# A change to a kernel

A Trainium2 kernel in Tile for eight cores. Each change is traced through the code before it is run; then its result is given, and at the end why.

## The inputs

From the reference program:

~~~python
kernel_name = 'mk_prb_d1_jaxref_r4_431418'
~~~

The reference program's inputs, by name, type and shape, before any split over the cores:

~~~text
L0_attn_hidden_states: bfloat16 [8, 512, 512]
L0_attn_w_q: bfloat16 [512, 512]
L0_attn_w_kv: bfloat16 [64, 512]
L0_attn_w_proj: bfloat16 [512, 512]
L0_attn_b_proj: bfloat16 [512]
L0_ffn_gate_w: bfloat16 [32, 512]
L0_ffn_gate_bias: bfloat16 [32]
L0_ffn_fc1_w: bfloat16 [256, 512]
L0_ffn_fc2_w: bfloat16 [512, 256]
L0_ffn_w1: bfloat16 [32, 256, 256]
L0_ffn_w2: bfloat16 [32, 256, 256]
L0_ffn_shared_up_w: bfloat16 [1024, 512]
L0_ffn_shared_down_w: bfloat16 [512, 1024]
~~~

## The kernel

This version passes the check below.

~~~python
import numpy as np
import ml_dtypes
import concourse.tile as tile
import concourse.bass as bass
from concourse import mybir
from concourse.dve_ops import TENSOR_MUL_SAT, TENSOR_TENSOR_REDUCE_ADD_MIN
from concourse.libnrt import (PhysicalAddress, get_dma_mask_from_physical,
                              logical_to_physical_core_id)
F32 = mybir.dt.float32
BF = mybir.dt.bfloat16
FP16 = mybir.dt.float16
U16 = mybir.dt.uint16
U32 = mybir.dt.uint32
I32 = mybir.dt.int32
AF = mybir.ActivationFunctionType
ALU = mybir.AluOpType
AX = mybir.AxisListType
NBF = ml_dtypes.bfloat16
def input_shard_spec():
    return {"L0_attn_hidden_states": (("core_a", "core_b", "hbm"), None, None)}
def _tables():
    d = 32
    inv = 1.0 / 10000.0 ** (np.arange(0, d, 2, dtype=np.float32) / d)
    t = np.arange(512, dtype=np.float32)
    fr = np.einsum("i,j->ij", t, inv)
    fr = np.concatenate([fr, fr], -1)
    sb = (np.arange(0, d, 2, dtype=np.float32) + 0.4 * d) / (1.4 * d)
    pw = (t - 256) / 128
    sc = sb[None, :] ** pw[:, None]
    sc = np.concatenate([sc, sc], -1)
    sgn = np.concatenate([-np.ones(16), np.ones(16)])[None, :]
    cq, sq = np.cos(fr) * sc, np.sin(fr) * sc * sgn
    ck, sk = np.cos(fr) / sc / 32, np.sin(fr) / sc / 32 * sgn
    tb = np.stack([cq, sq, ck, sk], 1)
    return np.ascontiguousarray(
        tb.reshape(4, 128, 4, 32).transpose(1, 0, 2, 3)).astype(np.float32)
def kernel(tc, ins, outs):
    nc = tc.nc
    x = ins["L0_attn_hidden_states"][0]
    W = {k[3:]: v for k, v in ins.items()}
    of = outs[0].rearrange("b s f -> (b s) f")
    E = mybir.EngineType
    p_ = np.arange(128)
    cb = np.zeros((128, 768), np.float32)
    cb[:, 0:128] = np.eye(128)
    cb[:, 128:256] = p_[:, None] < p_[None, :]
    cb[:, 640:768] = np.triu(np.full((128, 128), -1e30), 1)
    ch = np.zeros((128, 184), np.float16)
    ch[:, 0:16] = np.arange(16)
    ch[:, 16:48] = np.arange(32) - 32
    ch[:, 48:176] = (p_[:, None] % 16 == p_[None, :] % 16)
    ch[:, 176:184] = (p_[:, None] // 16 == np.arange(8)[None, :])
    tb_ = _tables().reshape(128, 512).astype(NBF)
    c16_d = nc.inline_tensor(np.concatenate([cb.astype(NBF).view(np.uint16), tb_.view(np.uint16),
                                             ch.view(np.uint16)], 1), "c16_c")
    cf = np.zeros((128, 4 + 512), np.float32)
    cf[:, 0:4] = p_[:, None] + 128 * np.arange(4)[None, :]
    cf[:, 4:] = _tables().reshape(128, 512)
    cf_d = nc.inline_tensor(cf, "cf_c")
    with tc.sbuf_pool(name="s", bufs=1) as sp, tc.psum_pool(name="pa", bufs=1) as pa:
        def T(shape, dt, name, bufs=1, tag=None):
            return sp.tile(shape, dt, name=name, bufs=bufs, tag=tag or name)
        def PS(name, shape=(128, 512), dt=F32, tag="mm", bufs=None, pool=pa):
            bufs = bufs or {"mm": 2}.get(tag, 1)
            return pool.tile(list(shape), dt, name=name, tag=tag, bufs=bufs)
        man = tc.manual_schedule(engines={E.PE, E.Activation, E.DVE, E.SP, E.Pool})
        man.__enter__()
        def tload(dst, src):
            return nc.sync.dma_start_transpose(out=dst, in_=src)
        def loadT(name, src, cols, **kw):
            t = T([128, cols // 128, src.shape[0]], BF, name, **kw)
            tload(t[:], src)
            return t
        xs = T([128, 4, 512], BF, "xs")
        for b in range(4):
            (nc.sync if b < 2 else nc.scalar).dma_start(out=xs[:, b, :], in_=x[b * 128:(b + 1) * 128, :])
        gT = loadT("gT", W["ffn_gate_w"][:, :], 512)
        xT = loadT("xT", x, 512, tag="b4")
        cct = T([128, 1464], U16, "cct")
        nc.sync.dma_start(out=cct[:], in_=c16_d[:, :])
        cbt = cct[:, 0:768].bitcast(BF)
        tabh = cct[:, 768:1280].bitcast(BF).rearrange("p (b k d) -> p b k d", b=4, k=4)
        cht = cct[:, 1280:1464].bitcast(FP16)
        idn, tri = cbt[:, 0:128], cbt[:, 128:256]
        gbias = T([128, 32], BF, "gbias")
        nc.scalar.dma_start(out=gbias[:],
                            in_=W["ffn_gate_bias"].rearrange("(o e) -> o e", o=1).broadcast_to([128, 32]))
        ones = T([128, 128], BF, "ones")
        nc.vector.memset(ones[:], 1.0)
        warm = T([128, 1], F32, "warm")
        nc.vector.memset(warm[:], 1.0)
        epst = T([128, 2], F32, "epst")
        nc.vector.memset(epst[:, 0:1], 1e-5)
        nc.vector.memset(epst[:, 1:2], 1e-30)
        nc.scalar.preload_act_table_set("natural_log_exp_and_others")
        wkvT = loadT("wkvT", W["attn_w_kv"][:, :], 512)
        cft = T([128, 516], F32, "cft")
        nc.sync.dma_start(out=cft[:], in_=cf_d[:, :])
        tab = cft[:, 4:516].rearrange("p (b k d) -> p b k d", b=4, k=4)
        wqT = loadT("wqT", W["attn_w_q"][:, :], 512)
        fc1T = loadT("fc1T", W["ffn_fc1_w"][:, :], 512)
        upT = loadT("upT", W["ffn_shared_up_w"][:, :], 512)
        w1f = W["ffn_w1"].rearrange("e i l -> (e i) l")
        w2f = W["ffn_w2"].rearrange("e l i -> (e l) i")
        w1T = [[T([128, 2, 1024], BF, f"w1T{g}{i}") for i in range(2)] for g in range(4)]
        w2T = [[T([128, 2, 1024], BF, f"w2T{g}{i}") for i in range(2)] for g in range(4)]
        downT = T([128, 8, 512], BF, "downT", 1, "upT")
        projT = T([128, 4, 512], BF, "projT")
        fc2T = T([128, 2, 512], BF, "fc2T", 1, "fc1T")
        bpr = T([128, 512], BF, "bpr")
        def wload():
            for g in range(4):
                for i in range(2):
                    r0 = g * 2048 + i * 1024
                    yield tload(w1T[g][i][:], w1f[r0:r0 + 1024, :])
                    yield tload(w2T[g][i][:], w2f[r0:r0 + 1024, :])
                if g == 1:
                    yield nc.sync.dma_start(out=bpr[0:1, :], in_=W["attn_b_proj"].rearrange("(o e) -> o e", o=1))
                    yield tload(downT[:, 0:4, :], W["ffn_shared_down_w"][:, 0:512])
                    yield tload(downT[:, 4:8, :], W["ffn_shared_down_w"][:, 512:1024])
            yield tload(projT[:], W["attn_w_proj"][:, :])
            yield tload(fc2T[:], W["ffn_fc2_w"][:, :])
        wl = wload()
        def wnext(n):
            for _ in range(n):
                next(wl, None)
        gsc = T([128, 4, 8], F32, "gsc")
        nc.gpsimd.memset(gsc[:], -1e30)
        g2 = T([128, 4, 8], F32, "g2")
        nc.gpsimd.memset(g2[:], 3e38)
        idx = T([128, 136], U16, "idx")
        nc.gpsimd.memset(idx[:, 128:136], 0)
        swT = T([128, 512], BF, "swT")
        nc.gpsimd.memset(swT[:], 0.0)
        cidx = T([128, 4, 40], U16, "cidx")
        nc.gpsimd.memset(cidx[:], 0)
        vaug = T([128, 4, 33], BF, "vaug")
        nc.gpsimd.memset(vaug[:, :, 32:33], 1.0)
        nc.gpsimd.memset(bpr[:], 0.0)
        yg = [T([128, 516, 2], BF, f"yg{g}") for g in range(4)]
        for g in range(4):
            nc.gpsimd.memset(yg[g][:], 0.0)
        st = T([128, 4, 6], F32, "st")
        mv = T([128, 4, 2], F32, "mv")
        rs = T([128, 4], F32, "rs")
        xn = T([128, 4, 512], BF, "xn", 1, "xnon")
        xnT = T([128, 4, 512], BF, "xnT")
        for b in range(4):
            nc.vector.bn_stats(out=st[:, b, :], in_=xs[:, b, :])
            nc.vector.bn_aggr(out=mv[:, b, :], in_=st[:, b, :])
        nc.scalar.activation(rs[:], mv[:, :, 1], AF.Ln, bias=epst[:, 0:1])
        nc.scalar.activation(rs[:], rs[:], AF.Exp, scale=-0.5)
        pb1_cm = tc.psum_pool(name="pb1", bufs=1)
        pb1 = pb1_cm.__enter__()
        GA = lambda name, shape, dt=F32: PS(name, shape, dt, tag="ga", bufs=2, pool=pb1)
        pg = GA("pg", (128, 5, 32))
        for c in range(4):
            nc.tensor.matmul(pg[:, 4, :], lhsT=ones[:], rhs=gT[:, c, :], start=(c == 0), stop=False,
                             skip_group_check=True)
        for b in range(4):
            for c in range(4):
                nc.tensor.matmul(pg[:, b, :], lhsT=xT[:, c, b * 128:(b + 1) * 128], rhs=gT[:, c, :],
                                 start=False, stop=(b == 3 and c == 3), skip_group_check=True)
        bce = lambda ap: ap.unsqueeze(2).broadcast_to([128, 4, 32])
        lg = T([128, 4, 32], F32, "lg")
        gs = T([128, 32], F32, "gs")
        tmp = T([128, 4, 32], F32, "tmpg")
        sg = T([128, 4, 32], F32, "sg")
        def norm(b):
            nc.vector.tensor_scalar(xn[:, b, :], xs[:, b, :], mv[:, b, 0:1], rs[:, b:b + 1],
                                    op0=ALU.subtract, op1=ALU.mult)
            pt = PS(f"xt{b}", (128, 4, 128), BF, tag="q", bufs=2, pool=pb1)
            for c in range(4):
                nc.tensor.transpose(pt[:, c, :], xn[:, b, c * 128:(c + 1) * 128], idn)
            return pt
        nc.vector.tensor_copy(gs[:], pg[:, 4, :])
        nc.vector.tensor_tensor(tmp[:], gs[:].unsqueeze(1).broadcast_to([128, 4, 32]), bce(mv[:, :, 0]), ALU.mult)
        nc.vector.tensor_tensor(lg[:], pg[:, 0:4, :], tmp[:], ALU.subtract)
        xt = {}
        nc.vector.tensor_tensor(lg[:], lg[:], bce(rs[:]), ALU.mult)
        xt[0] = norm(0)
        xt[1] = norm(1)
        nc.scalar.activation(sg[:], lg[:], AF.Exp, scale=-1.0)
        for b in range(4):
            if b > 1:
                xt[b] = norm(b)
            nc.scalar.copy(xnT[:, :, b * 128:(b + 1) * 128], xt[b][:])
        nc.vector.tensor_scalar(sg[:], sg[:], 1.0, None, op0=ALU.add)
        nc.vector.reciprocal(sg[:], sg[:])
        sb = T([128, 4, 32], F32, "sb")
        nc.vector.tensor_tensor(sb[:], sg[:], gbias[:].unsqueeze(1).broadcast_to([128, 4, 32]), ALU.add)
        hs = T([128, 8, 512], BF, "hs")
        def up(i, tag, dve):
            p = PS(f"up{i}", tag=tag)
            for c in range(4):
                nc.tensor.matmul(p[:], lhsT=upT[:, c, i * 128:(i + 1) * 128], rhs=xnT[:, c, :],
                                 start=(c == 0), stop=(c == 3))
            nc.scalar.activation(hs[:, i, :], p[:], AF.Relu)
            if dve:
                nc.vector.tensor_tensor(hs[:, i, :], hs[:, i, :], hs[:, i, :], ALU.mult)
            else:
                nc.scalar.activation(hs[:, i, :], hs[:, i, :], AF.Square)
        pk = PS("pk", (128, 4, 64), tag="mm")
        for b in range(4):
            for c in range(4):
                nc.tensor.matmul(pk[:, b, :], lhsT=xnT[:, c, b * 128:(b + 1) * 128], rhs=wkvT[:, c, :],
                                 start=(b == 0 and c == 0), stop=(b == 3 and c == 3), skip_group_check=True)
        kf = T([128, 4, 32], F32, "kf")
        nc.scalar.copy(kf[:], pk[:, :, 0:32])
        nc.scalar.copy(vaug[:, :, 0:32], pk[:, :, 32:64])
        pq, qf = {}, {}
        def qproj(b):
            pq[b] = PS(f"pq{b}", tag="q", pool=pb1, bufs=2)
            for c in range(4):
                nc.tensor.matmul(pq[b][:], lhsT=xnT[:, c, b * 128:(b + 1) * 128], rhs=wqT[:, c, :],
                                 start=(c == 0), stop=(c == 3))
            tag = "pb" if b in (0, 3) else "pT"
            qf[b] = T([128, 16, 32], BF if b < 3 else F32, f"qf{b}", {"pb": 2, "pT": 3}[tag], tag)
            nc.scalar.copy(qf[b][:].rearrange("p h d -> p (h d)"), pq[b][:])
        qproj(0)
        qproj(3)
        t8 = T([128, 16, 8], F32, "t8")
        for i in range(16):
            nc.vector.max(t8[:, i, :], sb[:, i // 4, (i % 4) * 8:(i % 4) * 8 + 8])
        t8v = t8[:].rearrange("p (b g) k -> p b g k", b=4)
        nc.vector.tensor_tensor(gsc[:, :, 0:4], t8v[:, :, :, 0], t8v[:, :, :, 1], ALU.add)
        g8 = T([128, 4, 8], F32, "g8")
        for b in range(4):
            nc.vector.max(g8[:, b, :], gsc[:, b, :])
        nc.vector.tensor_copy(g2[:, :, 0:2], g8[:, :, 0:2])
        gm = T([128, 4, 8], F32, "gm")
        for b in range(4):
            nc.vector.match_replace(gm[:, b, :], g2[:, b, :], gsc[:, b, :], -2e30)
        sel = T([128, 4, 4], BF, "sel")
        nc.vector.tensor_scalar(sel[:], gm[:, :, 0:4], -2e30, None, op0=ALU.is_equal)
        pr = GA("pr", (128, 5, 4))
        nc.tensor.matmul(pr[:, 0:4, :], lhsT=tri, rhs=sel[:], start=True, stop=False, skip_group_check=True)
        for b in range(3):
            nc.tensor.matmul(pr[:, b + 1:4, :], lhsT=ones[:],
                             rhs=sel[:, b:b + 1, :].broadcast_to([128, 3 - b, 4]),
                             start=False, stop=False, skip_group_check=True)
        for b in range(4):
            nc.tensor.matmul(pr[:, 4, :], lhsT=ones[:], rhs=sel[:, b, :], start=False, stop=(b == 3),
                             skip_group_check=True)
        xlp = T([128, 512, 2], BF, "xlp")
        for l in range(2):
            p = PS(f"xl{l}", tag=f"y{l}")
            for c in range(4):
                nc.tensor.matmul(p[:], lhsT=fc1T[:, c, l * 128:(l + 1) * 128], rhs=xnT[:, c, :],
                                 start=(c == 0), stop=(c == 3))
            nc.scalar.copy(xlp[:, :, l], p[:])
        qkT = T([128, 4, 5, 128], BF, "qkT")
        qk = [T([128, 640], BF, f"qk{b}") for b in range(4)]
        k1 = T([128, 2, 4, 32], F32, "k1")
        pl = nc.gpsimd
        pl.tensor_tensor(k1[:, 0], kf[:], tab[:, :, 2, :], ALU.mult)
        pl.tensor_tensor(k1[:, 1, :, 0:16], kf[:, :, 16:32], tab[:, :, 3, 0:16], ALU.mult)
        pl.tensor_tensor(k1[:, 1, :, 16:32], kf[:, :, 0:16], tab[:, :, 3, 16:32], ALU.mult)
        for b in range(4):
            pl.tensor_tensor(qk[b][:, 512:640].rearrange("p (j d) -> p j d", j=4),
                             k1[:, 0, b:b + 1, :].broadcast_to([128, 4, 32]),
                             k1[:, 1, b:b + 1, :].broadcast_to([128, 4, 32]), ALU.add)
        def rotary(b, eng):
            dt, tb = (BF, tabh) if b < 3 else (F32, tab)
            q1 = T([128, 16, 32], dt, f"q1{b}", 3, "t")
            q2 = T([128, 16, 32], dt, f"q2{b}", 3, "h")
            pv = qf[b]
            bc = lambda k, lo, hi: tb[:, b, k, lo:hi].unsqueeze(1).broadcast_to([128, 16, hi - lo])
            yield eng.tensor_tensor(q1[:], pv[:], bc(0, 0, 32), ALU.mult)
            yield eng.tensor_tensor(q2[:, :, 0:16], pv[:, :, 16:32], bc(1, 0, 16), ALU.mult)
            yield eng.tensor_tensor(q2[:, :, 16:32], pv[:, :, 0:16], bc(1, 16, 32), ALU.mult)
            yield eng.tensor_tensor(qk[b][:, 0:512].rearrange("p (h d) -> p h d", d=32), q1[:], q2[:], ALU.add)
        def flip(b):
            tload(qkT[:, b], qk[b][:])
        wnext(1)
        r0 = rotary(0, nc.vector)
        for _ in r0:
            pass
        flip(0)
        wnext(2)
        for _ in rotary(3, nc.gpsimd):
            pass
        msb = T([128, 4, 32], F32, "msb")
        gneg = T([128, 4, 4], F32, "gneg")
        nc.vector.tensor_scalar(gneg[:], gm[:, :, 0:4], -2e30, -1e30, op0=ALU.not_equal, op1=ALU.mult)
        nc.vector.tensor_tensor(msb[:].rearrange("p b (g k) -> p b g k", g=4),
                                sb[:].rearrange("p b (g k) -> p b g k", g=4),
                                gneg[:].unsqueeze(3).broadcast_to([128, 4, 4, 8]), ALU.add)
        v = T([128, 4, 4], F32, "v")
        nc.vector.scalar_tensor_tensor(v[:], pr[:, 0:4, :], -512.0, sel[:], op0=ALU.add, op1=ALU.mult)
        m8 = T([128, 4, 8], F32, "m8")
        p16 = T([128, 4, 4], F32, "p16")
        c16 = T([128, 4, 4], F32, "c16")
        mk = T([128, 4, 32], F32, "mk")
        nc.vector.max(m8[:, 0, :], msb[:, 0, :])
        nc.vector.tensor_scalar(p16[:], v[:], 0.0625, -0.46875, op0=ALU.mult, op1=ALU.add)
        nc.vector.max(m8[:, 1, :], msb[:, 1, :])
        nc.vector.tensor_scalar(c16[:], p16[:], 12582912.0, -12582912.0, op0=ALU.add, op1=ALU.add)
        nc.vector.max(m8[:, 2, :], msb[:, 2, :])
        nc.vector.scalar_tensor_tensor(p16[:], c16[:], -16.0, v[:], op0=ALU.mult, op1=ALU.add)
        b16 = T([128, 16, 32], FP16, "b16", 6, "swb")
        a16 = T([128, 16, 16], FP16, "a16")
        nc.vector.tensor_tensor(b16[:], cht[:, 16:48].unsqueeze(1).broadcast_to([128, 16, 32]),
                                c16[:].rearrange("p b g -> p (b g)").unsqueeze(2).broadcast_to([128, 16, 32]),
                                ALU.is_equal)
        nc.vector.tensor_tensor(a16[:], cht[:, 0:16].unsqueeze(1).broadcast_to([128, 16, 16]),
                                p16[:].rearrange("p b g -> p (b g)").unsqueeze(2).broadcast_to([128, 16, 16]),
                                ALU.is_equal)
        nc.vector.max(m8[:, 3, :], msb[:, 3, :])
        nc.vector.tensor_tensor(a16[:].rearrange("p (b g) m -> p b (g m)", b=4),
                                a16[:].rearrange("p (b g) m -> p b (g m)", b=4),
                                cft[:, 0:4].unsqueeze(2).broadcast_to([128, 4, 64]), ALU.mult)
        for b in range(4):
            nc.vector.match_replace(mk[:, b, :], m8[:, b, :], msb[:, b, :], -2e30)
        a16r = T([128, 16, 8, 16], FP16, "a16r", 3, "pT")
        for i in (0, 8):
            nc.vector.tensor_copy(a16r[:, i:i + 8], a16[:, i:i + 8, :].unsqueeze(2).broadcast_to([128, 8, 8, 16]))
        pi = GA("pi", (128, 128))
        for b in range(4):
            for g in range(4):
                nc.tensor.matmul(pi[:, g * 32:(g + 1) * 32],
                                 lhsT=a16r[:, b * 4 + g].rearrange("p a b -> p (a b)"),
                                 rhs=b16[:, b * 4 + g, :], start=(b == 0 and g == 0), stop=(b == 3 and g == 3),
                                 skip_group_check=True)
        for i in range(2):
            up(i, "mm", False)
        cw = T([128, 4, 32], F32, "cw")
        nc.vector.scalar_tensor_tensor(cw[:], mk[:], -2e30, sg[:], op0=ALU.is_equal, op1=ALU.mult)
        ws = T([128, 4], F32, "ws")
        nc.vector.tensor_reduce(ws[:], cw[:], axis=AX.X, op=ALU.add)
        nc.vector.reciprocal(ws[:], ws[:])
        nc.vector.tensor_copy(idx[:, 0:128], pi[:])
        nc.vector.scalar_tensor_tensor(cw[:], cw[:], 2.5, bce(ws[:]), op0=ALU.mult, op1=ALU.mult)
        sw = T([128, 4, 32], BF, "sw")
        nc.scalar.activation(cw[:], cw[:], AF.Ln, bias=epst[:, 1:2])
        nc.scalar.activation(sw[:], cw[:], AF.Exp, scale=0.5)
        cnti = T([128, 4], I32, "cnti")
        nc.vector.tensor_scalar(cnti[:], pr[:, 4, :], 1.0, None, op0=ALU.max)
        xpos = T([128, 4, 4, 8], FP16, "xpos")
        nc.vector.tensor_tensor(xpos[:].rearrange("p g b j -> p b g j"),
                                cht[:, 176:184].unsqueeze(1).unsqueeze(1).broadcast_to([128, 4, 4, 8]),
                                v[:].unsqueeze(3).broadcast_to([128, 4, 4, 8]), ALU.mult)
        qproj(1)
        pw = GA("pw", (32, 4, 128), BF)
        for b in range(4):
            nc.tensor.transpose(pw[:, b, :], sw[:, b, :], idn)
        nc.vector.tensor_copy(swT[0:32, :], pw[:].rearrange("p b t -> p (b t)"))
        qproj(2)
        pc = GA("pc", (128, 128))
        nc.tensor.matmul(pc[:], lhsT=cht[:, 48:176], rhs=xpos[:].rearrange("p g b j -> p (g b j)"),
                         start=True, stop=True)
        for _ in rotary(1, nc.vector):
            pass
        flip(1)
        nc.vector.tensor_scalar(cidx[:, :, 0:32], pc[:].rearrange("p (g c) -> p g c", g=4), 512.0, None, op0=ALU.add)
        for _ in rotary(2, nc.vector):
            pass
        xg = T([128, 4, 516, 2], BF, "xg")
        def gx(g):
            nc.gpsimd.indirect_copy(out=xg[:, g].rearrange("p s l -> p (s l)").bitcast(F32),
                                    data=xlp[:].rearrange("p s l -> p (s l)").bitcast(F32),
                                    idxs=idx[:, g * 32:g * 32 + 33], i_know_this_is_slow=True)
        rw = [T([128, 2, 512], BF, f"rw{g}") for g in range(4)]
        gx(0)
        for g in range(4):
            swg = T([128, 516], BF, f"swg{g}", 4, "swg")
            nc.gpsimd.indirect_copy(out=swg[:], data=swT[:], idxs=idx[:, g * 32:g * 32 + 33],
                                    i_know_this_is_slow=True)
            for e in range(2):
                nc.sync.dma_start(out=rw[g][0:128:32, e, :], in_=swg[8 * g + e:8 * g + 8:2, 0:512])
        flip(2)
        flip(3)
        wnext(1)
        for g in range(1, 4):
            gx(g)
        swb = []
        for g in range(4):
            for a in range(4):
                t = T([128, 2, 512], BF, f"swb{g}{a}", 6, "swb")
                nc.gpsimd.partition_broadcast(t[:].rearrange("p e s -> p (e s)"),
                                              rw[g][32 * a:32 * a + 1].rearrange("p e s -> p (e s)"))
                swb.append(t)
        nc.gpsimd.tensor_tensor(warm[:], warm[:], warm[:], ALU.add)
        pb1_cm.__exit__(None, None, None)
        ps_cm = tc.psum_pool(name="pb2", bufs=1, reuse_waits="tile")
        psp = ps_cm.__enter__()
        on = T([128, 4, 512], BF, "on", 1, "xnon")
        oT = T([128, 4, 4, 128], BF, "oT", 1, "wqT")
        class Batch:
            def __init__(self, b, n):
                self.b, self.n, self.nk = b, n, 128 * (b + 1)
                self.U = {0: 4, 1: 2, 2: 1, 3: 1}[b]
            def scores(self):
                b, n, U, nk = self.b, self.n, self.U, self.nk
                self.ps = [PS(f"s{b}_{n}_{j}", tag=f"s{j}", pool=psp) for j in range(4)]
                self.pb = T([128, U, 4, nk], BF, f"pb{b}{n}", 2, "pb")
                for u in range(U):
                    for j in range(4):
                        nc.tensor.matmul(self.ps[j][:, u * nk:(u + 1) * nk],
                                         lhsT=qkT[32 * j:32 * j + 32, b, n * U + u, :],
                                         rhs=qkT[32 * j:32 * j + 32, 0:b + 1, 4, :], start=True, stop=True)
            def softmax(self, half):
                U, nk = self.U, self.nk
                for i in range(2 * U * half, 2 * U * (half + 1)):
                    u, j = divmod(i, 4)
                    s1 = self.ps[j][:, u * nk:(u + 1) * nk]
                    nmx = T([128, 1], F32, f"nmx{self.b}{self.n}{i}", 8, "nmx")
                    nc.vector.custom_op(TENSOR_TENSOR_REDUCE_ADD_MIN, out=s1, in0=s1,
                                        in1=cbt[:, 768 - nk:768], s0=3e38, s1=-1.0,
                                        accum_out=nmx[:])
                    nc.scalar.activation(self.pb[:, u, j, :], s1, AF.Exp, bias=nmx[:], scale=-1.0)
            def flip(self):
                b, n, U = self.b, self.n, self.U
                self.pT = T([128, U * 4, b + 1, 128], BF, f"pT{b}{n}", 3, "pT")
                nc.sync.dma_start_transpose(out=self.pT[:].rearrange("p h k q -> p (h k) q"),
                                            in_=self.pb[:].rearrange("p u j k -> p (u j k)"))
            def av(self):
                b, n, U, pT = self.b, self.n, self.U, self.pT
                for w in range((U + 1) // 2):
                    u0, u1 = 2 * w, min(2 * w + 2, U)
                    nh = 4 * (u1 - u0)
                    po = PS(f"po{b}{n}{w}", (128, nh, 33), tag="mm")
                    for h in range(nh):
                        for kb in range(b + 1):
                            nc.tensor.matmul(po[:, h, :], lhsT=pT[:, u0 * 4 + h, kb, :], rhs=vaug[:, kb, :],
                                             start=(h == 0 and kb == 0), stop=(h == nh - 1 and kb == b),
                                             skip_group_check=True)
                    rc = T([128, 8], F32, f"rc{b}{n}{w}", 2, "rc")
                    nc.vector.reciprocal(rc[:, 0:nh], po[:, :, 32])
                    h0 = (n * U + u0) * 4
                    nc.vector.tensor_tensor(
                        on[:, b, h0 * 32:(h0 + nh) * 32].rearrange("p (h d) -> p h d", d=32), po[:, :, 0:32],
                        rc[:, 0:nh].unsqueeze(2).broadcast_to([128, nh, 32]), ALU.mult)
            def out_t(self):
                b = self.b
                if (self.n + 1) * self.U == 4:
                    pt = PS(f"ot{b}", (128, 4, 128), BF, tag="mm")
                    for c in range(4):
                        nc.tensor.transpose(pt[:, c, :], on[:, b, c * 128:(c + 1) * 128], idn)
                    nc.scalar.copy(oT[:, b], pt[:])
        regs, shp, py, hh = {}, {}, {}, {}
        def load_counts():
            for en in (E.PE, E.Activation, E.DVE):
                _, regs[en] = nc.values_load_multi_w_load_instructions(
                    cnti[0:1, 0:4], engines=[en], min_val=1, max_val=512,
                    skip_runtime_bounds_check_because="counts of 512 tokens, at least 1")
            for g in range(4):
                n_pe, n_act, n_dve = regs[E.PE][g], regs[E.Activation][g], regs[E.DVE][g]
                sp1, sp2 = nc.tensor.shape_register(2 * g), nc.tensor.shape_register(2 * g + 1)
                nc.tensor.move_shape([sp1, sp2], [[(1, n_pe)], [(2, n_pe)]])
                sa1, sa2, sa3 = (nc.scalar.shape_register(3 * g + i) for i in range(3))
                nc.scalar.move_shape([sa1, sa2, sa3], [[(1, n_act), (512, 2)], [(1, n_act)], [(2, n_act)]])
                sv = nc.vector.shape_register(g)
                nc.vector.move_shape([sv], [[(1, n_dve)]])
                shp[g] = (sp1, sp2, sa1, sa2, sa3, sv)
        def ffn1(x_):
            g, e = divmod(x_, 8)
            sp1, sp2, sa1, sa2, sa3, sv = shp[g]
            o = (e % 4) * 256
            t = T([128, 2, 512], BF, f"t{x_}", 3, "t")
            h = hh[x_] = T([128, 2, 512], BF, f"h{x_}", 3, "h")
            for i in range(2):
                p = PS(f"u{x_}{i}")
                for l in range(2):
                    nc.tensor.matmul(p[:].shape_from_register(sp1),
                                     lhsT=w1T[g][e // 4][:, l, o + i * 128:o + i * 128 + 128],
                                     rhs=xg[:, g, 0:512, l].shape_from_register(sp2),
                                     start=(l == 0), stop=(l == 1))
                nc.vector.custom_op(TENSOR_MUL_SAT, out=t[:, i, :].shape_from_register(sv),
                                    in0=p[:].shape_from_register(sv),
                                    in1=swb[4 * g + e // 2][:, e % 2, :].shape_from_register(sv),
                                    s0=3e38, s1=0.0)
            nc.scalar.activation(h[:].shape_from_register(sa1), t[:].shape_from_register(sa1), AF.Square)
        def ffn2(x_):
            g, e = divmod(x_, 8)
            sp1, sp2, sa1, sa2, sa3, sv = shp[g]
            o = (e % 4) * 256
            if e == 0:
                py[g] = [PS(f"py{g}{l}", tag=f"y{l}") for l in range(2)]
            for l in range(2):
                for i in range(2):
                    nc.tensor.matmul(py[g][l][:].shape_from_register(sp1),
                                     lhsT=w2T[g][e // 4][:, i, o + l * 128:o + l * 128 + 128],
                                     rhs=hh[x_][:, i, :].shape_from_register(sp1),
                                     start=(e == 0 and i == 0), stop=(e == 7 and i == 1))
            if e == 7:
                for l in range(2):
                    nc.scalar.activation(yg[g][:, 0:512, l].shape_from_register(sa3),
                                         py[g][l][:].shape_from_register(sa2), AF.Copy)
        acc = [T([128, 2, 512], F32, f"acc{i}", 1, f"w1T0{i}") for i in range(2)]
        def down(b):
            p = PS(f"dn{b}")
            for c in range(8):
                nc.tensor.matmul(p[:], lhsT=hs[:, c, b * 128:(b + 1) * 128], rhs=downT[:, c, :],
                                 start=(c == 0), stop=False)
            nc.tensor.matmul(p[:], lhsT=ones[:], rhs=bpr[:], start=False, stop=True)
            nc.vector.tensor_tensor(acc[b // 2][:, b % 2, :], p[:], xs[:, b, :], ALU.add)
        yab = T([128, 2, 516, 2], BF, "yab", 1, "b4")
        ylT = T([128, 512, 2], BF, "ylT", 1, "xlp")
        def gather(g):
            nc.gpsimd.indirect_copy(out=yab[:, g % 2].rearrange("p s l -> p (s l)").bitcast(F32),
                                    data=yg[g][:].rearrange("p s l -> p (s l)").bitcast(F32),
                                    idxs=cidx[:, g, 0:33], i_know_this_is_slow=True)
        def join(g):
            a = yab[:, 0, 0:512, :] if g == 1 else ylT[:]
            nc.vector.tensor_tensor(ylT[:], a, yab[:, g % 2, 0:512, :], ALU.add)
        batches = [Batch(0, 0)] + [Batch(1, n) for n in range(2)] + [Batch(2, n) for n in range(4)] + \
                  [Batch(3, n) for n in range(4)]
        plan = (0, 0, 2, 4, 4, 4, 5, 5, 4, 4, 0)
        nxt = 0
        for n, bt in enumerate(batches):
            bt.scores()
            bt.softmax(0)
            es = list(range(nxt, nxt + plan[n]))
            nxt += plan[n]
            if n == 0:
                load_counts()
                for i in range(2, 8):
                    up(i, ("y0", "y1", "mm")[i % 3], i > 3)
            for k, e in enumerate(es):
                ffn1(e)
                if e > 1:
                    ffn2(e - 2)
                if k == 0:
                    if n > 1:
                        batches[n - 2].av()
                    bt.softmax(1)
                    bt.flip()
                    wnext(2)
                if k == 1 and n > 1:
                    batches[n - 2].out_t()
                if k == 2 and 5 <= n < 9:
                    down(n - 5)
            if not es:
                bt.softmax(1)
                bt.flip()
                wnext(2)
        outp = {}
        def proj(b):
            outp[b] = PS(f"out{b}", tag=f"y{b}") if b < 2 else PS(f"out{b}", tag=f"s{b}", pool=psp)
            for c in range(4):
                nc.tensor.matmul(outp[b][:], lhsT=oT[:, b, c, :], rhs=projT[:, c, :], start=(c == 0), stop=False)
        gath = [nc.dram_tensor(f"gath{b}", [8, 128, 512], BF) for b in range(4)]
        order = (0, 1, 2, 3)
        def finish(b):
            for c in range(2):
                nc.tensor.matmul(outp[b][:], lhsT=ylT[:, b * 128:(b + 1) * 128, c], rhs=fc2T[:, c, :],
                                 start=False, stop=(c == 1))
            nc.vector.tensor_tensor(xs[:, b, :], outp[b][:], acc[b // 2][:, b % 2, :], ALU.add)
            nc.sync.dma_start(out=of[b * 128:(b + 1) * 128, :], in_=xs[:, b, :])
        wnext(30)
        ffn2(30)
        ffn2(31)
        gather(0)
        gather(1)
        join(1)
        gather(2)
        join(2)
        gather(3)
        batches[-3].av()
        batches[-2].av()
        proj(0)
        proj(1)
        join(3)
        finish(0)
        finish(1)
        proj(2)
        finish(2)
        batches[-1].av()
        batches[-1].out_t()
        proj(3)
        finish(3)
        ps_cm.__exit__(None, None, None)
        man.__exit__(None, None, None)
        with tc.collective(replica_groups=[list(range(8))], shared_outs=[g[:] for g in gath], sems=4) as cc:
            for arm in tc.SwitchCoreId([mybir.EngineType.Pool], n=512):
                rank = arm.logical % 8
                root = logical_to_physical_core_id(arm.logical - rank, arm.node_id_4 & 1, trn_type="TRN2")
                if rank:
                    pad = PhysicalAddress.from_phys(root, node_id=arm.node_id_4)
                    mask = get_dma_mask_from_physical(arm.pa.phys, root)
                    for b in order:
                        cc.remote_dma(gath[b][rank], xs[:, b, :], remote_sem=cc.sems[b],
                                      pid=pad.pnc, routing_id=pad.rid, dma_engine_mask=mask)
                else:
                    tot = 0
                    cc.wait_entry_barrier(synchronizes=[g[:] for g in gath])
                    for r in range(1, 8):
                        ph = logical_to_physical_core_id(arm.logical + r, arm.node_id_4 & 1, trn_type="TRN2")
                        tot += bin(get_dma_mask_from_physical(ph, root)).count("1")
                    for b in order:
                        cc.wait_inc(cc.sems[b], tot, acquire=[gath[b][:]])
                        nc.gpsimd.dma_start(out=outs[0][1:8, b * 128:(b + 1) * 128, :], in_=gath[b][1:8])
~~~

## The check

Each version is built for the chip and then run in the instruction-level simulator with its race detector on. The run must end, and the outputs must be finite and agree with the reference within bounds. A version can fail by a data race, a semaphore race, a deadlock, NaN or inf, wrong values, a read of memory that it has not written, or a refusal by the build. The simulator fills memory that was never written with NaN and refuses most reads of bytes that still belong to an earlier tile. Tile gives a tile its slot at its first write; tiles of one tag take their slots in the order in which the code first writes them, while other ready work may be reordered; a deadlock over slots is found when the kernel is built. The race detector takes semaphore waits and drains, with what follows from them, as order. Queue order serves between TensorE's matmuls and transposes, except in the row-tile case below; on another engine it does not order a compute instruction's write after an earlier compute instruction's read, whatever the distance. It also counts as data races, when nothing orders them, two engines on one PSUM bank and 32-partition quadrant, reads included; two matmuls from different row tiles of one tiling mode into one bank and quadrant; and two Pool instructions in which different Q7 cores both read or both write the same 16 partitions, the cores being counted from each operand's start partition. A wait on an engine's compute instruction covers its earlier compute instructions. Most reads of SBUF or PSUM bytes last written under another tensor's name are refused, padding included.

## Change 1, to the kernel above

~~~diff
--- before.py
+++ after.py
@@ -130,7 +130,7 @@
         nc.gpsimd.memset(g2[:], 3e38)
         idx = T([128, 136], U16, "idx")
         nc.gpsimd.memset(idx[:, 128:136], 0)
-        swT = T([128, 512], BF, "swT")
+        swT = T([128, 512, 2], BF, "swT")
         nc.gpsimd.memset(swT[:], 0.0)
         cidx = T([128, 4, 40], U16, "cidx")
         nc.gpsimd.memset(cidx[:], 0)
@@ -166,20 +166,25 @@
         gs = T([128, 32], F32, "gs")
         tmp = T([128, 4, 32], F32, "tmpg")
         sg = T([128, 4, 32], F32, "sg")
-        def norm(b):
+        def normv(b):
             nc.vector.tensor_scalar(xn[:, b, :], xs[:, b, :], mv[:, b, 0:1], rs[:, b:b + 1],
                                     op0=ALU.subtract, op1=ALU.mult)
+        def norm(b):
+            if b < 2:
+                normv(b)
             pt = PS(f"xt{b}", (128, 4, 128), BF, tag="q", bufs=2, pool=pb1)
             for c in range(4):
                 nc.tensor.transpose(pt[:, c, :], xn[:, b, c * 128:(c + 1) * 128], idn)
             return pt
+        xt = {}
+        for b in range(2):
+            xt[b] = norm(b)
+        for b in (2, 3):
+            normv(b)
         nc.vector.tensor_copy(gs[:], pg[:, 4, :])
         nc.vector.tensor_tensor(tmp[:], gs[:].unsqueeze(1).broadcast_to([128, 4, 32]), bce(mv[:, :, 0]), ALU.mult)
         nc.vector.tensor_tensor(lg[:], pg[:, 0:4, :], tmp[:], ALU.subtract)
-        xt = {}
         nc.vector.tensor_tensor(lg[:], lg[:], bce(rs[:]), ALU.mult)
-        xt[0] = norm(0)
-        xt[1] = norm(1)
         nc.scalar.activation(sg[:], lg[:], AF.Exp, scale=-1.0)
         for b in range(4):
             if b > 1:
@@ -190,12 +195,13 @@
         sb = T([128, 4, 32], F32, "sb")
         nc.vector.tensor_tensor(sb[:], sg[:], gbias[:].unsqueeze(1).broadcast_to([128, 4, 32]), ALU.add)
         hs = T([128, 8, 512], BF, "hs")
-        def up(i, tag, dve):
+        def up(i, tag):
             p = PS(f"up{i}", tag=tag)
             for c in range(4):
                 nc.tensor.matmul(p[:], lhsT=upT[:, c, i * 128:(i + 1) * 128], rhs=xnT[:, c, :],
                                  start=(c == 0), stop=(c == 3))
             nc.scalar.activation(hs[:, i, :], p[:], AF.Relu)
+        def sq(i, dve):
             if dve:
                 nc.vector.tensor_tensor(hs[:, i, :], hs[:, i, :], hs[:, i, :], ALU.mult)
             else:
@@ -249,9 +255,11 @@
                 nc.tensor.matmul(p[:], lhsT=fc1T[:, c, l * 128:(l + 1) * 128], rhs=xnT[:, c, :],
                                  start=(c == 0), stop=(c == 3))
             nc.scalar.copy(xlp[:, :, l], p[:])
+        up(0, "mm")
+        up(1, "mm")
         qkT = T([128, 4, 5, 128], BF, "qkT")
         qk = [T([128, 640], BF, f"qk{b}") for b in range(4)]
-        k1 = T([128, 2, 4, 32], F32, "k1")
+        k1 = T([128, 2, 4, 32], F32, "k1", 3, "h")
         pl = nc.gpsimd
         pl.tensor_tensor(k1[:, 0], kf[:], tab[:, :, 2, :], ALU.mult)
         pl.tensor_tensor(k1[:, 1, :, 0:16], kf[:, :, 16:32], tab[:, :, 3, 0:16], ALU.mult)
@@ -280,6 +288,21 @@
         wnext(2)
         for _ in rotary(3, nc.gpsimd):
             pass
+        regs, shp, py, hh = {}, {}, {}, {}
+        def load_counts():
+            for en in (E.PE, E.Activation, E.DVE):
+                _, regs[en] = nc.values_load_multi_w_load_instructions(
+                    cnti[0:1, 0:4], engines=[en], min_val=1, max_val=512,
+                    skip_runtime_bounds_check_because="counts of 512 tokens, at least 1")
+            for g in range(4):
+                n_pe, n_act, n_dve = regs[E.PE][g], regs[E.Activation][g], regs[E.DVE][g]
+                sp1, sp2 = nc.tensor.shape_register(2 * g), nc.tensor.shape_register(2 * g + 1)
+                nc.tensor.move_shape([sp1, sp2], [[(1, n_pe)], [(2, n_pe)]])
+                sa1, sa2, sa3 = (nc.scalar.shape_register(3 * g + i) for i in range(3))
+                nc.scalar.move_shape([sa1, sa2, sa3], [[(1, n_act), (512, 2)], [(1, n_act)], [(2, n_act)]])
+                sv = (nc.vector.shape_register(2 * g), nc.vector.shape_register(2 * g + 1))
+                nc.vector.move_shape(list(sv), [[(1, n_dve)], [(2, n_dve)]])
+                shp[g] = (sp1, sp2, sa1, sa2, sa3, sv)
         msb = T([128, 4, 32], F32, "msb")
         gneg = T([128, 4, 4], F32, "gneg")
         nc.vector.tensor_scalar(gneg[:], gm[:, :, 0:4], -2e30, -1e30, op0=ALU.not_equal, op1=ALU.mult)
@@ -322,8 +345,6 @@
                                  lhsT=a16r[:, b * 4 + g].rearrange("p a b -> p (a b)"),
                                  rhs=b16[:, b * 4 + g, :], start=(b == 0 and g == 0), stop=(b == 3 and g == 3),
                                  skip_group_check=True)
-        for i in range(2):
-            up(i, "mm", False)
         cw = T([128, 4, 32], F32, "cw")
         nc.vector.scalar_tensor_tensor(cw[:], mk[:], -2e30, sg[:], op0=ALU.is_equal, op1=ALU.mult)
         ws = T([128, 4], F32, "ws")
@@ -340,12 +361,17 @@
         nc.vector.tensor_tensor(xpos[:].rearrange("p g b j -> p b g j"),
                                 cht[:, 176:184].unsqueeze(1).unsqueeze(1).broadcast_to([128, 4, 4, 8]),
                                 v[:].unsqueeze(3).broadcast_to([128, 4, 4, 8]), ALU.mult)
+        pw = GA("pw", (16, 2, 4, 128), BF)
+        for l in range(2):
+            for b in range(4):
+                nc.tensor.transpose(pw[:, l, b, :], sw[:, b, l:32:2], idn)
+        nc.vector.tensor_copy(swT[0:16, :, 0], pw[:, 0].rearrange("p b t -> p (b t)"))
+        nc.scalar.copy(swT[0:16, :, 1], pw[:, 1].rearrange("p b t -> p (b t)"))
+        load_counts()
         qproj(1)
-        pw = GA("pw", (32, 4, 128), BF)
-        for b in range(4):
-            nc.tensor.transpose(pw[:, b, :], sw[:, b, :], idn)
-        nc.vector.tensor_copy(swT[0:32, :], pw[:].rearrange("p b t -> p (b t)"))
         qproj(2)
+        up(2, "y0")
+        up(3, "y1")
         pc = GA("pc", (128, 128))
         nc.tensor.matmul(pc[:], lhsT=cht[:, 48:176], rhs=xpos[:].rearrange("p g b j -> p (g b j)"),
                          start=True, stop=True)
@@ -360,25 +386,26 @@
             nc.gpsimd.indirect_copy(out=xg[:, g].rearrange("p s l -> p (s l)").bitcast(F32),
                                     data=xlp[:].rearrange("p s l -> p (s l)").bitcast(F32),
                                     idxs=idx[:, g * 32:g * 32 + 33], i_know_this_is_slow=True)
-        rw = [T([128, 2, 512], BF, f"rw{g}") for g in range(4)]
+        rw = [T([128, 512, 2], BF, f"rw{g}") for g in range(4)]
         gx(0)
+        gx(1)
         for g in range(4):
-            swg = T([128, 516], BF, f"swg{g}", 4, "swg")
-            nc.gpsimd.indirect_copy(out=swg[:], data=swT[:], idxs=idx[:, g * 32:g * 32 + 33],
-                                    i_know_this_is_slow=True)
-            for e in range(2):
-                nc.sync.dma_start(out=rw[g][0:128:32, e, :], in_=swg[8 * g + e:8 * g + 8:2, 0:512])
+            swg = T([128, 516, 2], BF, f"swg{g}", 2, "swg")
+            nc.gpsimd.indirect_copy(out=swg[:].rearrange("p s l -> p (s l)").bitcast(F32),
+                                    data=swT[:].rearrange("p s l -> p (s l)").bitcast(F32),
+                                    idxs=idx[:, g * 32:g * 32 + 33], i_know_this_is_slow=True)
+            nc.sync.dma_start(out=rw[g][0:128:32], in_=swg[4 * g:4 * g + 4, 0:512, :])
         flip(2)
         flip(3)
         wnext(1)
-        for g in range(1, 4):
+        for g in range(2, 4):
             gx(g)
         swb = []
         for g in range(4):
             for a in range(4):
-                t = T([128, 2, 512], BF, f"swb{g}{a}", 6, "swb")
-                nc.gpsimd.partition_broadcast(t[:].rearrange("p e s -> p (e s)"),
-                                              rw[g][32 * a:32 * a + 1].rearrange("p e s -> p (e s)"))
+                t = T([128, 512, 2], BF, f"swb{g}{a}", 6, "swb")
+                nc.gpsimd.partition_broadcast(t[:].rearrange("p s l -> p (s l)"),
+                                              rw[g][32 * a:32 * a + 1].rearrange("p s l -> p (s l)"))
                 swb.append(t)
         nc.gpsimd.tensor_tensor(warm[:], warm[:], warm[:], ALU.add)
         pb1_cm.__exit__(None, None, None)
@@ -438,21 +465,6 @@
                     for c in range(4):
                         nc.tensor.transpose(pt[:, c, :], on[:, b, c * 128:(c + 1) * 128], idn)
                     nc.scalar.copy(oT[:, b], pt[:])
-        regs, shp, py, hh = {}, {}, {}, {}
-        def load_counts():
-            for en in (E.PE, E.Activation, E.DVE):
-                _, regs[en] = nc.values_load_multi_w_load_instructions(
-                    cnti[0:1, 0:4], engines=[en], min_val=1, max_val=512,
-                    skip_runtime_bounds_check_because="counts of 512 tokens, at least 1")
-            for g in range(4):
-                n_pe, n_act, n_dve = regs[E.PE][g], regs[E.Activation][g], regs[E.DVE][g]
-                sp1, sp2 = nc.tensor.shape_register(2 * g), nc.tensor.shape_register(2 * g + 1)
-                nc.tensor.move_shape([sp1, sp2], [[(1, n_pe)], [(2, n_pe)]])
-                sa1, sa2, sa3 = (nc.scalar.shape_register(3 * g + i) for i in range(3))
-                nc.scalar.move_shape([sa1, sa2, sa3], [[(1, n_act), (512, 2)], [(1, n_act)], [(2, n_act)]])
-                sv = nc.vector.shape_register(g)
-                nc.vector.move_shape([sv], [[(1, n_dve)]])
-                shp[g] = (sp1, sp2, sa1, sa2, sa3, sv)
         def ffn1(x_):
             g, e = divmod(x_, 8)
             sp1, sp2, sa1, sa2, sa3, sv = shp[g]
@@ -466,9 +478,9 @@
                                      lhsT=w1T[g][e // 4][:, l, o + i * 128:o + i * 128 + 128],
                                      rhs=xg[:, g, 0:512, l].shape_from_register(sp2),
                                      start=(l == 0), stop=(l == 1))
-                nc.vector.custom_op(TENSOR_MUL_SAT, out=t[:, i, :].shape_from_register(sv),
-                                    in0=p[:].shape_from_register(sv),
-                                    in1=swb[4 * g + e // 2][:, e % 2, :].shape_from_register(sv),
+                nc.vector.custom_op(TENSOR_MUL_SAT, out=t[:, i, :].shape_from_register(sv[0]),
+                                    in0=p[:].shape_from_register(sv[0]),
+                                    in1=swb[4 * g + e // 2][:, 0:512, e % 2].shape_from_register(sv[1]),
                                     s0=3e38, s1=0.0)
             nc.scalar.activation(h[:].shape_from_register(sa1), t[:].shape_from_register(sa1), AF.Square)
         def ffn2(x_):
@@ -513,10 +525,9 @@
             bt.softmax(0)
             es = list(range(nxt, nxt + plan[n]))
             nxt += plan[n]
-            if n == 0:
-                load_counts()
-                for i in range(2, 8):
-                    up(i, ("y0", "y1", "mm")[i % 3], i > 3)
+            if n < 2:
+                up(4 + 2 * n, "mm")
+                up(5 + 2 * n, "mm")
             for k, e in enumerate(es):
                 ffn1(e)
                 if e > 1:
@@ -531,10 +542,14 @@
                     batches[n - 2].out_t()
                 if k == 2 and 5 <= n < 9:
                     down(n - 5)
-            if not es:
+            if not es and n < 2:
                 bt.softmax(1)
                 bt.flip()
                 wnext(2)
+                for i in ((0, 1, 4, 5) if n == 0 else (2, 3, 6, 7)):
+                    sq(i, i >= 4)
+        bt.softmax(1)
+        bt.flip()
         outp = {}
         def proj(b):
             outp[b] = PS(f"out{b}", tag=f"y{b}") if b < 2 else PS(f"out{b}", tag=f"s{b}", pool=psp)
~~~

### Trace

1. Hunks in order.
- `swT` becomes [128,512,2] BF (1024 to 2048 B per partition).
- `normv` is split from `norm`; `xt[0]` and `xt[1]` move ahead of the `gs`/`tmp`/`lg` chain.
- `up` loses its square, which becomes `sq`.
- `up(0)` and `up(1)` move to just after the `xl` matmuls (tag mm).
- `k1` joins tag "h" (3 slots).
- `load_counts` moves up; the vector engine gets two shape registers per group.
- `pw` becomes (16,2,4,128) BF, evacuated by DVE and ACT into `swT`.
- `up(2)`/`up(3)` go on y0/y1 after `qproj(2)`.
- `rw` and `swb` become [128,512,2]; `swg` becomes [128,516,2] with 2 slots; `gx(1)` moves up.
- `ffn1` reads `swb` with step 2.
- `up(4..7)` and the `sq` calls sit in batches 0 and 1; the last batch's softmax and flip come after the loop.

2. SBUF. `swT` adds 1024 B. `k1` had 2*4*32*4 = 1024 B of its own and now fits an "h" slot of 2048 B. `swg` was 4*1032 = 4128 B and is 2*2064 = 4128 B, before each slot is padded to 32 B. `rw` and `swb` keep 2048 B. No net growth, so space is not at issue.

3. Norm. DVE now runs `normv` 0..3 and then the pg reads. Every `normv` needs `mv` and `rs`, both written earlier; `rs` comes from ACT, which waits on DVE only for bn_aggr. The `xt2` transposes need a "q" slot, freed by the ACT copy of `xt[0]`; that copy follows Exp of `lg`, and DVE reaches `lg` without needing PE beyond `pg`. PE issues `pg` before any transpose. No cycle; `xn[:, 2:4]` is written by `normv` before `norm(2)` reads it.

4. Tag "h". First writes run k1 (Pool), q20 (DVE), q23 (Pool), q21, q22 (DVE), then h0. Could q21 wait forever on `k1`? `k1`'s last reads are the four `qk[b][:, 512:640]` adds on Pool, issued before `rotary(3, nc.gpsimd)` and depending only on `kf` and `tab`. q22 takes q20's slot after `rotary(0)`; h0 can take q23's after Pool's rotary. `k1` is written whole ([:,0] plus two halves of [:,1]) before it is read. Closed.

5. PSUM tags. The mm order is pk, up0, up1, up4, up5, up6, up7, then the u, po, ot and dn tiles. up1 takes pk's slot, freed by the ACT copies to `kf` and `vaug`, which precede it on ACT. y0/y1: xl, up2/up3, then py, then out0/out1. Tag "ga": pg, pr, pi, pw, pc. pw reuses pi's bank, freed by the `idx[:, 0:128]` copy. pc reuses pr's; pr's last reader is the `cnti` op on DVE, and it stands before pw and pc in the code. "pa" needs 2+1+1 banks and "pb1" 2+2, so eight hold.

6. `pw` itself: 2*4*128*2 B = 2048 B, exactly one bank. Each transpose has a stationary operand of 128 partitions by 16 columns at step 2, and writes 128 contiguous 2-byte outputs: even length, 4-byte starts. By the Trainium skill's PSUM page such pairs land in place and transposes of 2-byte elements never accumulate, so the repeated clearing of bits is harmless.

7. Can the two evacuations collide? `nc.vector.tensor_copy(swT[0:16, :, 0], pw[:, 0]...)` and `nc.scalar.copy(swT[0:16, :, 1], pw[:, 1]...)` read one bank and one quadrant from two engines, which counts as a race if unordered. Tile's bank tracking serializes any same-bank pair of two engines within a tensor, and both sides are the one tile `pw`. It therefore places a wait between them. Their SBUF outputs interleave by 2-byte elements but share no bytes; SBUF has no whole-word write rule here, and `xlp[:, :, l]` is written in the same layout. The earlier Pool memset is an ordinary tracked dependency for both writers.

8. Expert mapping. `sw[:, b, l:32:2]` puts expert 2p+l on partition p. For group g, `swg[4 * g:4 * g + 4, 0:512, :]` has partition 4g+a, holding experts 8g+2a+l; it lands on rw partition 32a. `ffn1` takes `swb[4*g+e//2]` and lane e%2: expert 8g+2(e//2)+(e%2) = 8g+e. For g=0,e=0 this is 0; g=1,e=5 gives 13; g=3,e=7 gives partition 15, lane 1, expert 31. Correct.

9. Gather. Output bitcast to F32 is 516 elements, data 512, indices 33 columns: the same shapes as `gx`. Partitions 16..127 of `swT` hold the memset's zeros. The DMA reads 512 of 516 positions, 4 partitions of 1024 elements on both sides. `partition_broadcast` reads only rows 32a, which it wrote. All Pool gather operands start at partition 0, so the core counting matches.

10. Two `swg` slots. swg2 on Pool waits for the rw0 DMA. On SP, rw0 stands behind `flip(1)`, which needs DVE's `rotary(1)`. That needs pq1 and qf1: qf1 takes one of three "pT" slots (a16r, qf1, qf2). DVE on the way also waits for pc, fed by `xpos`, with PE running qproj(1), qproj(2), up2, up3 first; up2 and up3 need only ACT's xl copies. None of these waits on swg2. rw1 likewise precedes rw2 on SP. No deadlock.

11. `load_counts` earlier. `cnti` is written by DVE above it, and the loads on PE, ACT and DVE depend only on that. The registers feed the same `shp` tuple. `sv` is now a pair, used as `sv[0]` for t and p, `sv[1]` for `swb`. `[(2, n_dve)]` matches the step of `swb[...][:, 0:512, e % 2]`, as sp2 does for `xg`. PE already uses 8 shape registers and ACT 12; DVE now uses 8. The printed lines do not show DVE's limit. DVE reads p from PSUM and swb from SBUF, so only one input is PSUM.

12. `up`/`sq`. All eight indices: up 0,1; 2,3; 4,5 at n=0; 6,7 at n=1. Squares: (0,1,4,5) at n=0, (2,3,6,7) at n=1, each after its Relu; `plan[0]` and `plan[1]` are 0, so the branch runs. `down` first reads at n=5. Does `downT` overwrite `upT` too soon? wnext has consumed 4 before batch 0 and 8 after n=1; bpr and the first half of downT are items 9 and 10, at n=2, after up(7) in the code. Closed.

13. Loop tail. At n=10 `es` is empty; `bt.softmax(1)` and `bt.flip()` run right after the loop with bt = the last batch. The lost wnext(2) matters not: 21 items are gone by n=8, and `wnext(30)` remains.

14. Pool change to pb2: the new ACT reader of `pw` is one more tracked reader before a score tile takes its bank.

15. Weighing. No place follows through to a fault. The riskiest new access is the pair of DVE and ACT reads of the one `pw` bank, closed by both naming the same tile, which Tile serializes by bank. Remaining doubt lies in the swg slot wait and DVE's shape registers. The forecast is that it passes.

Verdict before the run: it passes the check (chance of passing: 84 in 100).

### Result

The version passed the check.

## Why change 1 passed

A near version was refused by the build:

~~~text
ValueError: Not enough space for pool "s" with 208.25 kb per partition, max_allocated=0 in MemoryType.SB. There was 207.8740234375 kb per partition left
Pool allocated at kernel.py:72
~~~

From that version to this one:

~~~diff
--- before.py
+++ after.py
@@ -260,5 +260,5 @@
         qkT = T([128, 4, 5, 128], BF, "qkT")
         qk = [T([128, 640], BF, f"qk{b}") for b in range(4)]
-        k1 = T([128, 2, 4, 32], F32, "k1")
+        k1 = T([128, 2, 4, 32], F32, "k1", 3, "h")
         pl = nc.gpsimd
         pl.tensor_tensor(k1[:, 0], kf[:], tab[:, :, 2, :], ALU.mult)
~~~

The place that could most easily have broken is the SBUF total of pool "s". `swT = T([128, 512, 2], BF, "swT")` takes 2048 B per partition instead of 1024. The line that pays for it is `k1 = T([128, 2, 4, 32], F32, "k1", 3, "h")`: `k1` needs 2·4·32·4 = 1024 B and goes into a tag whose three slots are already 2048 B each (`q23` in F32, `h`: 2·512·2 B), so it adds nothing.

The near version differs only in that line. There `k1` has a slot of its own, and the build refused: pool "s" wanted 208.25 kb with 207.8740234375 kb left, 0.376 kb short. Taking 1 kb off gives 207.25 kb, which fits with 0.624 kb (639 B) to spare. That total is computed from the message, not printed by a run. The rule is that tiles of one tag share `bufs` slots sized to the largest.

Sharing also keeps order: `q21` takes `k1`'s slot, and `k1`'s last readers, the four Pool adds into `qk[b][:, 512:640]`, depend on nothing from `q21`, so no slot cycle arises.

On a chip. No chip run of this version is shown, and a pass in the simulator leaves that open.

The trace in hindsight. The forecast was right. Steps 2 and 4 decided it: +1024 B for `swT`, −1024 B for `k1`, and no slot cycle on "h".

Step 2's "space is not at issue" holds for the change as written, because its sum shows no net growth over a kernel that fits. It does not say how tight the pool is: 639 B are left, and the near version without the move was refused.

Step 10's "DVE on the way also waits for pc" is false for `flip(1)`: `cidx`, the reader of `pc`, comes after `rotary(1)` and `flip(1)`. The conclusion stands.

Step 3's "waits on DVE only for bn_aggr" leaves out the `epst` memset, read as bias; it stands earlier on DVE.

Step 11 left DVE's shape-register limit open, and step 15 the `swg` slots. The pass settles both for the build and simulator: eight registers and two slots were accepted.

To carry over. When a tile grows in a nearly full SBUF pool, set every byte gained against every byte freed; where a tile moves to a shared tag, check that it fits the slot and that its last readers do not depend on the tile that takes the slot next.
